# A change to a kernel

A Trainium2 kernel in raw Bass. Each change is traced through the code before it is run; then its result is given, and at the end why.

## The inputs

From the reference program:

~~~python
kernel_name = 'mk_hybrid_d1_jaxref_r8_b0eea7'
~~~

The reference program's inputs, by name, type and shape:

~~~text
L0_attn_a_x: float32 [4, 1024, 128]
L0_attn_a_Wv: float32 [128, 256]
L0_attn_a_bv: float32 [256]
L0_attn_a_Wg: float32 [128, 256]
L0_attn_a_bg: float32 [256]
L0_attn_a_Win: float32 [128, 128]
L0_attn_a_bin_: float32 [128]
L0_attn_a_Wout: float32 [256, 128]
L0_attn_a_bout: float32 [128]
L0_attn_a_g_qq: float32 [128]
L0_attn_a_b_qq: float32 [128]
L0_attn_a_g_qk: float32 [128]
L0_attn_a_b_qk: float32 [128]
L0_attn_a_g_lq: float32 [128]
L0_attn_a_b_lq: float32 [128]
L0_attn_a_g_lk: float32 [128]
L0_attn_a_b_lk: float32 [128]
L0_attn_b_q_w: float32 [16, 64, 128]
L0_attn_b_q_b: float32 [16, 1, 64]
L0_attn_b_k_w: float32 [16, 64, 128]
L0_attn_b_k_b: float32 [16, 1, 64]
L0_attn_b_v_w: float32 [16, 64, 128]
L0_attn_b_v_b: float32 [16, 1, 64]
L0_attn_b_l_w: float32 [128, 1024]
L0_attn_b_l_b: float32 [1, 128]
L0_ffn_Wr: float32 [128, 8]
L0_ffn_W1: float32 [8, 128, 512]
L0_ffn_b1: float32 [8, 512]
L0_ffn_W2: float32 [8, 512, 128]
L0_ffn_b2: float32 [8, 128]
~~~

## The kernel

This version passes the check below. Parts that the changes do not touch are left out, as marked.

~~~python
from contextlib import ExitStack
import concourse.bass as bass
from concourse import mybir
F32 = mybir.dt.float32
F32R = mybir.dt.float32r
BF16 = mybir.dt.bfloat16
U32 = mybir.dt.uint32
I32 = mybir.dt.int32
ALU = mybir.AluOpType
ACT = mybir.ActivationFunctionType
X_AXIS = mybir.AxisListType.X
P = 128
B = 4
S = 1024
T = S // P
HALF = 512
GROUP = 32
INNER = 256
EH = INNER // P
# ... lines 20 to 32 left out
def bass_hybrid(nc, x, wv, bv, wg, win, wout, bout, cols_a, wr, w1, b1, w2, b2, wqkv, bqk, bvv, wl, bl, out):
    with ExitStack() as keep:
        def sb(name, shape, dt=F32, stack=keep):
            return stack.enter_context(nc.sbuf_tensor(name, shape, dt))
        def sem(name):
            return keep.enter_context(nc.semaphore(name))
        bank = keep.enter_context(nc.psum_tensor("bank", [P, 8, HALF], F32))
# ... lines 40 to 60 left out
        before = sb("before", [P, P], BF16)
# ... lines 62 to 81 left out
        a_split = sem("a_split")
        c_bias = sem("c_bias")
        consts = sem("consts")
        magic_set = sem("magic_set")
        pool_step = sem("pool_step")
        dve_step = sem("dve_step")
        zeroed = sem("zeroed")
        la_xhat, la_tr, la_xT, la_hi, la_lo = (sem(n) for n in ("la_xhat", "la_tr", "la_xT", "la_hi", "la_lo"))
        lf_xhat, lf_tr, lf_xT = (sem(n) for n in ("lf_xhat", "lf_tr", "lf_xT"))
        la_rstd, lf_rstd = sem("la_rstd"), sem("lf_rstd")
        a_bias, a_lq = sem("a_bias"), sem("a_lq")
        a_xproj, a_gproj, a_vproj, a_lktr = sem("a_xproj"), sem("a_gproj"), sem("a_vproj"), sem("a_lktr")
        a_sq, a_sl, a_kv, a_o, a_out = sem("a_sq"), sem("a_sl"), sem("a_kv"), sem("a_o"), sem("a_out")
        a_xs, a_gs, a_v, a_lkt, a_usq = sem("a_xs"), sem("a_gs"), sem("a_v"), sem("a_lkt"), sem("a_usq")
        a_feat, a_vbias, a_u, a_at = sem("a_feat"), sem("a_vbias"), sem("a_u"), sem("a_at")
        a_state, a_gated, a_res = sem("a_state"), sem("a_gated"), sem("a_res")
        f_lg, f_pos, f_str, f_h, f_y, f_ytr = (sem(n) for n in ("f_lg", "f_pos", "f_str", "f_h", "f_y", "f_ytr"))
        f_sub, f_exp, f_m, f_idx = sem("f_sub"), sem("f_exp"), sem("f_m"), sem("f_idx")
        f_kept = sem("f_kept")
        f_plc = sem("f_plc")
        f_xs, f_ha, f_ya, f_ys = (sem(n) for n in ("f_xs", "f_ha", "f_ya", "f_ys"))
        f_sc, f_ld, f_st, f_comb = (sem(n) for n in ("f_sc", "f_ld", "f_st", "f_comb"))
        f_ga = [sem("f_ga0"), sem("f_ga1")]
# ... lines 105 to 110 stand in the diff
        c_ctx = [sem("c_ctx0"), sem("c_ctx1")]
        c_out, c_res = sem("c_out"), sem("c_res")
        m_xhat, m_tr, m_xT = (sem(n) for n in ("m_xhat", "m_tr", "m_xT"))
        g_full, g_free, g_xhat, g_exp, g_chosen, g_idx = (sem(n) for n in ("g_full", "g_free", "g_xhat", "g_exp", "g_chosen", "g_idx"))
        g_sc, g_ld, g_st, g_comb = (sem(n) for n in ("g_sc", "g_ld", "g_st", "g_comb"))
        g_ga = [sem("g_ga0"), sem("g_ga1")]
        t_hi, t_lo, t_oh = sem("t_hi"), sem("t_lo"), sem("t_oh")
        t_own, t_ld, t_w, t_sum, t_res = (sem(n) for n in ("t_own", "t_ld", "t_w", "t_sum", "t_res"))
        t_rows, t_ahi, t_alo = sem("t_rows"), sem("t_ahi"), sem("t_alo")
        stored = sem("stored")
        waits = sem("waits")
        def hold(engine, s, value):
            engine.wait_ge(s, value)
            engine.sem_inc(waits, 1)
        class Steps:
            def __init__(self, engine, s):
                self.engine, self.sem, self.n = engine, s, 0
            def wait(self):
                self.engine.wait_ge(self.sem, self.n)
            def done(self, ins):
                self.n = self.n + 1
                ins.then_inc(self.sem, 1)
            def then(self, ins):
                self.done(ins)
                self.wait()
        per_row = {
            a_xproj: 2, a_gproj: 4, a_vproj: 4, a_lktr: 2, a_sq: 2, a_sl: 2, a_kv: 4, a_o: 4, a_out: 2,
            a_xs: 2, a_gs: 4, a_v: 4, a_lkt: 2, a_usq: 2, a_feat: 3, a_lq: 1, a_vbias: 4, a_u: 2, a_at: 2, a_state: T - 1,
            a_gated: 4, a_res: 2,
# ... lines 140 to 144 left out
        def shift_vector(v, step, c0, done, n=T):
# ... lines 146 to 162 left out
        def xhat_scalar(c0, b, xh, half, done):
            for t in range(4 * half, 4 * half + 4):
# ... lines 165 to 167 left out
        def a_rows_scalar(a, row):
# ... lines 169 to 173 left out
            for half in range(2):
                xhat_scalar(N_MAIN[row], row, xhat, half, la_xhat)
        def route_norm_scalar(a, k):
# ... lines 177 to 181 left out
            for half in range(2):
                xhat_scalar(N_ROUTE, k, route_rows(k), half, lf_xhat)
        def last_norm_vector(v, step):
# ... lines 185 to 189 left out
            for half in range(2):
                xhat_vector(v, 0, k, xhat_r, half, lf_xhat)
# ... lines 192 to 197 left out
        def xT_scalar(a, row, bk):
            for h in range(2):
                c = slice(h * HALF, (h + 1) * HALF)
# ... lines 201 to 203 left out
                nc.scalar.activation(xT_hi[:, c], xT[:, c], ACT.Copy).then_inc(la_hi, 1)
        def xT_lo_vector(v, row):
            for h in range(2):
                c = slice(h * HALF, (h + 1) * HALF)
                v.wait_ge(la_hi, 2 * row + h + 1)
                nc.vector.tensor_tensor(xT_lo[:, c], xT[:, c], xT_hi[:, c].bitcast(F32), ALU.subtract).then_inc(la_lo, 1)
        def half_turned(xh, half, bk):
            for t in range(4):
                ins = nc.tensor.transpose(bank[:, bk, t * P:(t + 1) * P], xh[:, 4 * half + t, :], ident[:])
# ... lines 213 to 221 left out
        def route_turn_scalar(a, k, bk):
            for h in range(2):
                a.wait_ge(lf_tr, 2 * k + h + 1)
                nc.scalar.activation(xT_r[:, h * HALF:(h + 1) * HALF], bank[:, bk + h, :], ACT.Copy).then_inc(lf_xT, 1)
        def cols(i, n=P):
            return slice(i * n, (i + 1) * n)
# ... lines 228 to 250 left out
        POS_A, POS_F = (5, HALF - T * E), (1, 0)
# ... lines 252 to 259 left out
        def positions(pe, m, at):
            pe.wait_ge(f_m, m + 1)
            bk, c = at
            flat = bank[:, bk, c:c + T * E]
            pos = flat.rearrange("p (t e) -> p t e", e=E)
            nc.tensor.matmul(flat, before[:], chosen[:].rearrange("p t e -> p (t e)"), start=True, stop=False)
            for t in range(T - 1):
                ins = nc.tensor.matmul(pos[:, t + 1:T, :], ones[:], chosen[:, t:t + 1, :].to_broadcast([P, T - 1 - t, E]),
                                       start=False, stop=(t == T - 2))
            ins.then_inc(f_pos, 1)
        def slots_tensor(pe, m, src, places):
            pe.wait_ge(f_ld, 16 * (m + 1))
            for bk, lo, hi in places:
# ... lines 273 to 277 left out
        def slots_ahead_tensor(pe, m, src, places):
            pe.wait_ge(f_ld, 16 * (m + 1))
            for bk, lo, hi in places:
# ... lines 281 to 294 left out
        def experts_tensor(pe, m, beside, residual=None, turned=TR, begun=False, following=None):
# ... lines 296 to 325 left out
            if following is not None:
# ... lines 327 to 329 left out
            for bk, lo, hi in turned if following is None else TR_AHEAD:
# ... lines 331 to 333 left out
        def first_batch_tensor(pe):
            def beside(e):
                if e == 1:
                    positions(pe, 3, POS_F)
                if e == E - 1:
                    pe.wait_ge(f_kept, 3)
# ... lines 340 to 357 left out
        def first_norm_scalar(a):
            def beside(e):
                if e == E:
                    for h in range(2):
                        c = slice(h * HALF, (h + 1) * HALF)
# ... lines 363 to 368 left out
        def slots_scalar(a, m, places):
            for i, (bk, lo, hi) in enumerate(places):
# ... lines 371 to 377 left out
        def slots_back_scalar(a, m, places, kept_st=None):
            if kept_st:
                a.wait_ge(f_st, kept_st)
            for i, (bk, lo, hi) in enumerate(places):
# ... lines 382 to 443 left out
        def kept_vector(v, step, m, at):
# ... lines 445 to 450 left out
            nc.vector.tensor_scalar(tmp[:], pos, float(CAP - 1), None, ALU.min).then_inc(f_kept, 1)
        def place_gpsimd(p, step, m):
            b = m - 1
            p.wait_ge(f_kept, m)
# ... lines 455 to 501 left out
        def scatter_in_attention(p, m, next_row=None):
            r = m + 2
            hold(p, f_idx, m + 1)
            hold(p, a_vproj, 4 * r + 4)
# ... lines 506 to 516 left out
            for k in range(4):
                hold(p, a_o, 4 * r + k + 1)
                scatter(p, m, [7 + k])
                if k == 1 and next_row is not None:
# ... lines 521 to 524 left out
        def scatter_in_next(p, m):
# ... lines 526 to 528 left out
            for k in range(2):
                hold(p, a_gproj, 4 * r + 2 * k + 2)
# ... lines 531 to 549 left out
        def store_slots(sp, m, b):
            hold(sp, f_ys, 3 * (m + 1))
            sp.dma_start(yslots[bass.ds(b * SLOTS, SLOTS), :].rearrange("(i p) c -> p i c", p=P), slots_sb[:]).then_inc(f_st, 16)
        stage_a = ExitStack()
        xhat_r1 = sb("xhat_r1", [P, T, P], stack=stage_a)
        xT_hi, xT_lo = (sb(n, [P, S], F32R, stack=stage_a) for n in ("xT_hi", "xT_lo"))
        wa_sb = sb("wa_sb", [P, P + 2 * INNER], stack=stage_a)
        wa_hi, wa_lo = (sb(n, [P, P + 2 * INNER], F32R, stack=stage_a) for n in ("wa_hi", "wa_lo"))
        WG, WVA = P, P + INNER
        wout_sb = sb("wout_sb", [P, EH, P], stack=stage_a)
        bv_sb = sb("bv_sb", [P, INNER], stack=stage_a)
        ca = sb("ca", [P, 11], stack=stage_a)
        m_quad = sb("m_quad", [P, P], stack=stage_a)
        m_lin = sb("m_lin", [P, P], stack=stage_a)
        base = sb("base", [P, S], stack=stage_a)
        qqT, qkT, lqT, lkT = (sb(n, [P, S], stack=stage_a) for n in ("qqT", "qkT", "lqT", "lkT"))
        gateT = sb("gateT", [P, EH, S], stack=stage_a)
        vact = sb("vact", [P, T, INNER], stack=stage_a)
        lk = sb("lk", [P, T, P], stack=stage_a)
        relu_m = sb("relu_m", [P, S], stack=stage_a)
        attnT = sb("attnT", [P, S], stack=stage_a)
        state = sb("state", [P, T, INNER], stack=stage_a)
        V_BANK = [6, 7, 0, 1]
        KV_BANK = [6, 6, 7, 7, 4, 4, 5]
        slots2, slots3 = (buf[:].rearrange("p t c -> p (t c)")[:, 0:SLOTS].rearrange("p (i c) -> p i c", c=P) for buf in (vact, state))
        def a_tensor(pe, row, route=None, places=None, turn=False, slots=None):
            r = row + 1
            for h in range(2):
                pe.wait_ge(la_hi, 2 * row + h + 1)
                x_hi, x_lo, o = xT_hi[:, cols(h, HALF)], xT_lo[:, cols(h, HALF)], bank[:, 1 - h, :]
                nc.tensor.matmul(o, wa_hi[:, 0:P], x_hi, start=True, stop=False)
# ... lines 581 to 619 stand in the diff
                                       start=True, stop=True)
                if t % 4 == 3:
                    ins.then_inc(a_sq, 1)
            pe.wait_ge(a_lq, r + 1)
            pe.wait_ge(a_vbias, 4 * r + 4)
            for t in range(T):
                ins = nc.tensor.matmul(bank[:, t // 4, cols(t % 4)], lkT[:, cols(t)], lqT[:, cols(t)],
                                       start=True, stop=True)
                if t % 4 == 3:
                    ins.then_inc(a_sl, 1)
            pe.wait_ge(a_v, 4 * r + 4)
            pe.wait_ge(a_lkt, 2 * r + 2)
            for t in range(T - 1):
                ins = nc.tensor.matmul(bank[:, KV_BANK[t], cols(t % 2, INNER)], lk[:, t, :], vact[:, t, :],
                                       start=True, stop=True)
                if t % 2 or t == T - 2:
                    ins.then_inc(a_kv, 1)
            pe.wait_ge(a_at, 2 * r + 2)
            for e in range(EH):
                for t in range(T):
                    o = bank[:, (2 if e == 0 else 0) + t // 4, cols(t % 4)]
                    ins = nc.tensor.matmul(o, vact[:, t, cols(e)], attnT[:, cols(t)], start=True, stop=(t == 0))
                    if t > 0:
# ... lines 643 to 646 left out
                        ins.then_inc(a_o, 1)
                if e == 0 and route is not None:
                    route_turn_tensor(pe, route, LN_BESIDE)
            if turn:
                pe.wait_ge(a_gated, 4 * r + 2)
                a_turn_tensor(pe, row + 1, LN_NEXT)
            if route is not None:
                pe.wait_ge(load_r, 16)
                logits_tensor(pe, route, 5)
            if slots is not None:
                pe.wait_ge(a_state, 7 * (r + 1))
                pe.wait_ge(a_gated, 4 * r + 2)
                slots_tensor(pe, slots, slots_sb, TR)
            pe.wait_ge(a_gated, 4 * r + 4)
            for t in range(T):
                for e in range(EH):
                    ins = nc.tensor.matmul(bank[:, 6 + t // 4, cols(t % 4)], gateT[:, e, cols(t)], wout_sb[:, e, :],
                                           start=(e == 0), stop=(e == EH - 1))
                if t % 4 == 3:
                    ins.then_inc(a_out, 1)
        def a_scalar(a, row, route=None, turn=False):
            r = row + 1
# ... lines 669 to 677 stand in the diff
            nc.scalar.activation(lqT[:], base[:], ACT.Identity, bias=ca[:, 8:9], scale=ca[:, 7:8]).then_inc(a_lq, 1)
            for k in range(4):
                a.wait_ge(a_vbias, 4 * r + k + 1)
                nc.scalar.activation(vact[:, 2 * k:2 * k + 2, :], vact[:, 2 * k:2 * k + 2, :], ACT.Silu).then_inc(a_v, 1)
            for h in range(2):
                a.wait_ge(a_lktr, 2 * r + h + 1)
                nc.scalar.activation(lk[:, 4 * h:4 * h + 4, :], bank[:, 4 + h, :].rearrange("p (t c) -> p t c", c=P),
                                     ACT.Copy).then_inc(a_lkt, 1)
            for h in range(2):
                a.wait_ge(a_u, 2 * r + h + 1)
                nc.scalar.activation(relu_m[:, cols(h, HALF)], relu_m[:, cols(h, HALF)], ACT.Square).then_inc(a_usq, 1)
            if route is not None:
                route_norm_scalar(a, route)
            if turn:
                a_rows_scalar(a, row + 1)
            if route is not None:
                route_turn_scalar(a, route, LN_BESIDE)
            if turn:
                xT_scalar(a, row + 1, LN_NEXT)
            if route is not None:
                probs_scalar(a, route + 1)
        def a_residual_vector(v, row):
            r = row + 1
            v.wait_ge(a_bias, row + 1)
            for h in range(2):
                v.wait_ge(a_out, 2 * r + h + 1)
                xr = xres[:, row * T + 4 * h:row * T + 4 * h + 4, :]
                nc.vector.tensor_tensor(xr, bank[:, 6 + h, :].rearrange("p (t c) -> p t c", c=P), xr, ALU.add).then_inc(a_res, 1)
            hold(v, a_res, 2 * r + 2)
        def a_vector(v, step, row, route=None, places=None):
# ... lines 708 to 712 left out
            if places is not None:
                kept_vector(v, step, places + 1, POS_A)
            if route is not None:
# ... lines 716 to 720 left out
            for k in range(4):
                v.wait_ge(a_vproj, 4 * r + k + 1)
                nc.vector.tensor_tensor(vact[:, 2 * k:2 * k + 2, :], bank[:, V_BANK[k], :].rearrange("p (t c) -> p t c", c=INNER),
                                        bv_sb[:].unsqueeze(1).to_broadcast([P, 2, INNER]), ALU.add).then_inc(a_vbias, 1)
            if route is not None:
# ... lines 726 to 729 left out
            for h in range(2):
                v.wait_ge(a_sq, 2 * r + h + 1)
                nc.vector.scalar_tensor_tensor(
                    out=relu_m[:, cols(h, HALF)].rearrange("p (t c) -> p t c", c=P),
                    in0=bank[:, 2 + h, :].rearrange("p (t c) -> p t c", c=P), scalar=0.0,
                    in1=m_quad[:].unsqueeze(1).to_broadcast([P, 4, P]), op0=ALU.max, op1=ALU.mult).then_inc(a_u, 1)
            for h in range(2):
                v.wait_ge(a_sl, 2 * r + h + 1)
                step.done(nc.vector.tensor_tensor(
                    attnT[:, cols(h, HALF)].rearrange("p (t c) -> p t c", c=P),
# ... lines 740 to 742 left out
            for h in range(2):
                v.wait_ge(a_usq, 2 * r + h + 1)
                nc.vector.tensor_tensor(attnT[:, cols(h, HALF)], relu_m[:, cols(h, HALF)], attnT[:, cols(h, HALF)],
                                        ALU.add).then_inc(a_at, 1)
            for t in range(1, T):
                v.wait_ge(a_kv, 4 * r + (t + 1) // 2)
                kv = bank[:, KV_BANK[t - 1], cols((t - 1) % 2, INNER)]
# ... lines 750 to 754 left out
            for e in range(EH):
# ... lines 756 to 759 left out
                for h in range(2):
                    v.wait_ge(a_o, 4 * r + 2 * e + h + 1)
                    nc.vector.tensor_tensor(gateT[:, e, cols(h, HALF)], bank[:, (2 if e == 0 else 0) + h, :],
                                            gateT[:, e, cols(h, HALF)], ALU.mult).then_inc(a_gated, 1)
            if row == 0:
                a_stats_vector(v, step, 2)
            if route is not None:
# ... lines 767 to 769 left out
            if route is not None:
# ... lines 771 to 776 left out
        kst = [sb(f"k{i}", [P, S], stack=stage_c) for i in range(2)]
        kst2 = [sb(f"ks{i}", [P, S], stack=stage_c) for i in range(2)]
# ... lines 779 to 790 left out
        FIRST_PJ = (7, 6, 5, 2, 4, 5)
# ... lines 792 to 794 left out
        def rows(h):
            return slice(h * HD, (h + 1) * HD)
# ... lines 797 to 815 left out
        def project(pe, pi, k, bk):
            b, row = pi // PAIRS, pi % PAIRS
            xT_c = xTs[b % 2]
            if pi == 0 and k == 0:
                pe.wait_ge(load_c, 48)
            if pi == 0 and k < 2:
                pe.wait_ge(m_xT, k + 1)
            elif row == 0 and k == 0:
                pe.wait_ge(g_free, chunk_at(b - 1, 29) + 1)
            if k < 4:
                c = (WK, WK, WQ, WQ2)[k]
                for h in range(2):
                    ins = nc.tensor.matmul(bank[rows(h), bk, :], wqkv_sb[:, row, c + h * HD:c + (h + 1) * HD], xT_c[:, cols(k % 2, HALF)],
                                           start=True, stop=True)
            else:
                for t in range(4):
                    for h in range(2):
                        ins = nc.tensor.matmul(bank[rows(h), bk, cols(t)], xT_c[:, cols(8 * (k - 4) + 2 * t + h, HD)],
                                               wqkv_sb[:, row, WV:WV + P], start=True, stop=True)
            ins.then_inc(c_proj, 1)
        def split(g):
            return g not in CHUNK and not (g - 1 in CHUNK and CHUNK[g - 1][1] in ("lg", "pos"))
        def pj_bank(g):
            if split(g):
                return bank[:, PJ[0]:PJ[0] + 2, 0:HALF // 2]
            return bank[:, PJ[0], :].rearrange("p (b c) -> p b c", c=HALF // 2)
        def project_piece(g, r, first, t):
# ... lines 843 to 845 left out
            if k < 4:
                c = (WK, WK, WQ, WQ2)[k]
                n = HALF // 2 if split(g) else HALF
                for h in range(2):
                    ins = nc.tensor.matmul(bank[rows(h), PJ[0] + t, 0:n], wqkv_sb[rows(r), row, c + h * HD:c + (h + 1) * HD],
                                           xT_c[rows(r), k % 2 * HALF + t * n:k % 2 * HALF + (t + 1) * n], start=first, stop=not first)
                return ins
            bk, i, n = (PJ[0] + t // 2, t % 2, 2) if split(g) else (PJ[0], t, 4)
            for h in range(2):
                ins = nc.tensor.matmul(bank[rows(h), bk, cols(i)], xT_c[rows(r), cols(8 * (k - 4) + 2 * t + h, HD)],
                                       wqkv_sb[rows(r), row, WV:WV + P], start=first and i == 0, stop=not first and i == n - 1)
            return ins
        def out_piece(g, r, first, t):
            pi, k = g // T - 1, g % T - 6
            bk, i, n = (PJ[0] + t // 2, t % 2, 2) if split(g) else (PJ[0], t, 4)
            for h in range(2):
                ins = nc.tensor.matmul(bank[rows(h), bk, cols(i)], ctxT[pi % 2][rows(r), cols(8 * k + 2 * t + h, HD)],
                                       wl_sb[rows(r), pi % PAIRS, :], start=first and i == 0, stop=not first and i == n - 1)
# ... lines 864 to 868 left out
        def out_tensor(pe, pi, n, bk):
            if n == 0:
                for half in range(2):
                    pe.wait_ge(c_ctx[half], pi + 1)
            for t in range(4):
                for h in range(2):
                    ins = nc.tensor.matmul(bank[rows(h), bk, cols(t)], ctxT[pi % 2][:, cols(8 * n + 2 * t + h, HD)], wl_sb[:, pi % PAIRS, :],
                                           start=True, stop=True)
            ins.then_inc(c_out, 1)
        def out_vector(v, pi, n, src):
            b = pi // PAIRS
            v.wait_ge(c_out, 2 * pi + n + 1)
            if n == 0:
                v.wait_ge(c_res, 2 * pi)
            xr = xres[:, b * T + 4 * n:b * T + 4 * n + 4, :]
            xr = xr.rearrange("p (b t) c -> p b t c", b=2)
            nc.vector.tensor_tensor(xr, src.rearrange("p b (t c) -> p b t c", c=P), xr, ALU.add).then_inc(c_res, 1)
        def qk_evac(a, pi, k, src):
            row, par = pi % PAIRS, pi % 2
            if pi == 0 and k == 2:
                a.wait_ge(c_bias, 1)
            a.wait_ge(c_proj, 6 * pi + k + 1)
            dst = (kst if k < 2 else qst)[par][:, cols(k % 2, HALF)].rearrange("p (b c) -> p b c", c=HALF // 2)
            c, scale = ((2, 1.0), (2, 1.0), (0, HD ** -0.5), (1, HD ** -0.5))[k]
            nc.scalar.activation(dst, src, ACT.Identity, bias=bqk_sb[:, row, c:c + 1], scale=scale).then_inc(c_hi, 1)
        def v_evac(v, pi, k, src):
            v.wait_ge(c_proj, 6 * pi + k + 1)
            nc.vector.tensor_tensor(vst[pi % 2][:, 4 * (k - 4):4 * (k - 3), :].rearrange("p (b t) c -> p b t c", b=2),
                                    src.rearrange("p b (t c) -> p b t c", c=P),
                                    bvv_sb[:, pi % PAIRS, :].unsqueeze(1).unsqueeze(1).to_broadcast([P, 2, 2, P]), ALU.add).then_inc(c_pev, 1)
        def score_part(pe, g, h, half):
            pi, j = g // T, g % T
# ... lines 901 to 907 stand in the diff
            kk = (kst2 if n else kst)[pi % 2]
            for c in range(2):
                ins = nc.tensor.matmul(bank[rows(c), SC[h][n], :], kk[r, cols(2 * j + c, HD)], qst[pi % 2][r, cols(n, HALF)],
                                       start=True, stop=True)
            if half == 1:
                ins.then_inc(c_qk, 1)
        def scores(pe, g, h):
            for half in range(2):
                score_part(pe, g, h, half)
        def context_part(pe, g, r, n, first):
            j, s = g % T, g % 2
            for h in range(2):
                ins = nc.tensor.matmul(bank[rows(h), CX[n], :], vsc[s][rows(r), rows(h)], prob[g % 3][h][rows(r), cols(n, HALF)],
                                       start=(j == 0 and first), stop=(j == T - 1 and not first))
            return ins
        def context_low(pe, g):
            pi, j = g // T, g % T
            if j > 0:
                pe.wait_ge(c_av, g)
            elif pi > 0:
                pe.wait_ge(c_ctx[0], pi)
            pe.wait_ge(c_vs, g + 1)
# ... lines 930 to 940 left out
        def score_exp(a, g):
# ... lines 942 to 944 left out
            for h in range(2):
                a.wait_ge(c_max, 2 * g + h + 1)
                nc.scalar.activation(prob[g % 3][h][:].rearrange("p (n c) -> p n c", c=HALF), bank[:, SC[h][0]:SC[h][0] + 2, :],
# ... lines 948 to 958 left out
        def ctx_low_vector(v, pi):
# ... lines 960 to 962 left out
            nc.vector.tensor_copy(ctxT[pi % 2][:, cols(0, HALF)], bank[:, CX[0], :]).then_inc(c_ctx[0], 1)
        def ctx_high_scalar(a, pi):
# ... lines 965 to 967 left out
            nc.scalar.activation(ctxT[pi % 2][:, cols(1, HALF)], bank[:, CX[1], :], ACT.Copy).then_inc(c_ctx[1], 1)
        def pj_wait(pe, pi, j):
            if j == 0 and (pi + 1) % PAIRS == 0:
                pe.wait_ge(g_free, chunk_at(pi // PAIRS, 29) + 1)
            if j == 6:
                for half in range(2):
                    pe.wait_ge(c_ctx[half], pi)
            if j == 0 and pi >= 2:
                pe.wait_ge(c_res, 2 * (pi - 1))
            elif j == 0 and pi == 0:
                pe.wait_ge(c_hi, 2)
            elif j == 0:
                pe.wait_ge(c_pev, 2 * (pi + 1))
            elif j < 5:
                pe.wait_ge(c_hi, 4 * (pi + 1) + j)
# ... lines 983 to 1003 left out
        def turned(bk, lo, hi, src, r):
            for t in range(lo, hi):
                for c in range(2):
                    ins = nc.tensor.matmul(bank[rows(c), bk, cols(2 * t + r, HD)], src(t)[rows(r), rows(c)], ident[rows(r), rows(r)],
                                           start=True, stop=True)
            return ins
        def chunk_piece(pe, g, r, first, q):
# ... lines 1011 to 1024 left out
            elif kind == "lg":
                for t in (2 * q, 2 * q + 1):
                    for h in range(2):
                        ins = nc.tensor.matmul(bank[rows(h), bk, t * E:(t + 1) * E], xT_r[rows(r), cols(2 * t + h, HD)], wr_sb[rows(r), :],
                                               start=first and t == 0, stop=not first and t == T - 1)
            elif kind == "pos":
                pos = bank[:, bk, 0:T * E].rearrange("p (t e) -> p t e", e=E)
                if q == 0:
                    for c in range(2):
                        nc.tensor.matmul(bank[rows(c), bk, 0:T * E], before[rows(r), rows(c)],
                                         chosen[rows(r)].rearrange("p t e -> p (t e)"), start=first, stop=False)
                for t in (range(3) if q == 0 else range(3, T - 1)):
                    for c in range(2):
                        ins = nc.tensor.matmul(pos[rows(c), t + 1:T, :], ones[rows(r), rows(c)],
                                               chosen[rows(r), t:t + 1, :].to_broadcast([HD, T - 1 - t, E]),
                                               start=False, stop=not first and t == T - 2)
            elif kind == "up":
                e = i // 2
                for h in range(2):
                    ins = nc.tensor.matmul(bank[rows(h), bk, cols(q, CAP)], w1_sb[rows(r), e, cols(4 * (i % 2) + 2 * q + h, HD)],
                                           xsT[rows(r), cols(e, CAP)], start=first and q == 0, stop=not first and q == 1)
            else:
                for h in range(2):
                    ins = nc.tensor.matmul(bank[rows(h), bk, 0:CAP], w2_sb[rows(r), i, q, rows(h)], hT[rows(r), i % 2, q, :],
# ... lines 1049 to 1051 left out
        def chunk_scalar(a, g):
# ... lines 1053 to 1062 left out
            if kind == "xr":
                nc.scalar.activation(xT_r[:, cols(i, HALF)], src, ACT.Copy).then_inc(g_free, 1)
            elif kind == "ln":
                nc.scalar.activation(xTs[(b + 1) % 2][:, cols(i, HALF)], src, ACT.Copy).then_inc(g_free, 1)
# ... lines 1067 to 1091 left out
        def newton_vector(v, step, c0, rounds, first, n=T):
# ... lines 1093 to 1104 left out
        def xhat_vector(v, c0, b, xh, half, done):
            for t in range(4 * half, 4 * half + 4):
# ... lines 1107 to 1109 left out
        def c_norm_vector(v, step, b, piece):
            c0 = T
            if piece < 2:
                stats_vector(v, step, c0, b, range(4 * piece, 4 * piece + 4))
            elif piece == 2:
                aggr_vector(v, step, c0)
            elif piece == 3:
                newton_vector(v, step, c0, 1, True)
            elif piece == 4:
                newton_vector(v, step, c0, NEWTON - 1, False)
            elif piece < 7:
                if b == 1:
                    v.wait_ge(m_xT, 2)
                elif b > 1:
                    v.wait_ge(g_free, chunk_at(b - 2, 29) + 1)
                xhat_vector(v, c0, b, xhat, piece - 5, m_xhat)
            else:
                xb = xres[:, b * T:(b + 1) * T, :]
                v.wait_ge(m_xhat, 2 * (b + 1))
                step.done(nc.vector.tensor_tensor(xb, xb, bl_sb[:].unsqueeze(1).to_broadcast([P, T, P]), ALU.add))
# ... lines 1130 to 1207 left out
                c = k * T + t
                nc.vector.scalar_tensor_tensor(out=row_of(fb, t), in0=src[:, k, t, :], scalar=wtok_ring[:, fb, c:c + 1], in1=row_of(fb, t),
                                               op0=ALU.mult, op1=ALU.add).then_inc(f_comb, 1)
        COMBINE = {5: (0, 0, 4), 6: (0, 4, 8), 14: (1, 0, 4), 15: (1, 4, 8)}
        COMBINE_0 = {5: (1, 0, 0, 4), 6: (1, 0, 4, 8), 14: (1, 1, 0, 4), 15: (1, 1, 4, 8),
                     31: (2, 0, 0, 4), 32: (2, 0, 4, 8), 33: (2, 1, 0, 4), 34: (2, 1, 4, 8)}
        def side_vector(v, step, g):
            b, s = g // STEPS, g % STEPS
            if b == 0 and s in COMBINE_0:
                fb, k, lo, hi = COMBINE_0[s]
                first_combine_vector(v, step, fb, k, range(lo, hi))
            if b > 0 and s in COMBINE:
                k, lo, hi = COMBINE[s]
                f_combine_vector(v, step, b, k, range(lo, hi))
            if 7 <= s < 14:
                f_norm_vector(v, step, b, s - 7)
            if 16 <= s < 19:
                f_route_vector(v, step, b, s - 16)
            if 20 <= s < 22:
                f_route_vector(v, step, b, s - 17)
            if b < B - 1 and 22 <= s < 29:
                c_norm_vector(v, step, b + 1, s - 22)
# ... lines 1230 to 1244 stand in the diff
                pi, j = g // T, g % T
                pj = pi < NPAIRS - 1 if j < 6 else pi > 0
                last_read = j == 0 and pi > 0
                if pj:
                    halves = halves + 1
                if g < LAST - 1:
                    scores(pe, g + 2, 0)
                context_low(pe, g)
                if not last_read:
                    context_high(pe, g)
                if g < LAST - 1:
                    scores(pe, g + 2, 1)
                if last_read:
                    context_high(pe, g)
                if pj:
                    pj_wait(pe, pi, j)
                if g in CHUNK:
                    chunks = chunks + 1
                    long = CHUNK[g][1] in LONG
                    pieces = 4 if long else 2
                    whole = (1 if j < 4 else 4) if pj else 0
                    chunk_wait(pe, g)
# ... lines 1267 to 1329 left out
            for n in range(2):
                out_tensor(pe, NPAIRS - 1, n, PJ[n])
            slots_tensor(pe, B, slots_sb, TR[:2] + [(0, *TR[2][1:])])
        def c_scalar(a):
            for k in range(4):
                qk_evac(a, 0, k, bank[:, FIRST_PJ[k], :].rearrange("p (b c) -> p b c", c=HALF // 2))
            score_exp(a, 0)
            score_exp(a, 1)
            for g in range(LAST + 1):
                pi, j = g // T, g % T
                if j == 0 and pi > 0:
                    ctx_high_scalar(a, pi - 1)
                if 1 <= j < 5 and pi < NPAIRS - 1:
                    qk_evac(a, pi + 1, j - 1, pj_bank(g - 1))
                if g - 1 in CHUNK and CHUNK[g - 1][1] != "lg":
                    chunk_scalar(a, g - 1)
                if g - 2 in CHUNK and CHUNK[g - 2][1] == "lg":
                    chunk_scalar(a, g - 2)
                if g < LAST - 1:
                    score_exp(a, g + 2)
            ctx_high_scalar(a, NPAIRS - 1)
        def c_vector(v, step):
# ... lines 1352 to 1363 stand in the diff
                pi, j = g // T, g % T
                if g < LAST - 1:
                    score_max(v, g + 2, 0)
                if g < LAST:
                    scale_v(v, step, g + 1)
                if g < LAST - 1:
                    score_max(v, g + 2, 1)
                side_vector(v, step, g)
                if j in (4, 5) and pi < NPAIRS - 1:
                    v_evac(v, pi + 1, j, pj_bank(g))
                if j == T - 1:
                    ctx_low_vector(v, pi)
                if j >= 6 and pi > 0:
                    out_vector(v, pi - 1, j - 6, pj_bank(g))
            for n in range(2):
                out_vector(v, NPAIRS - 1, n, bank[:, PJ[n], :].rearrange("p (b c) -> p b c", c=HALF // 2))
            hold(v, c_res, 2 * NPAIRS)
        def k_swap(sp, pi):
            hold(sp, c_hi, 4 * pi + 2)
            for h in range(2):
                sp.dma_start(kst2[pi % 2][rows(1 - h), :], kst[pi % 2][rows(h), :]).then_inc(c_dup[h], 16)
# ... lines 1385 to 1392 stand in the diff
                    k_swap(sp, pi + 1)
                fb = (b - 1) % B
                slots = slice(fb * SLOTS, (fb + 1) * SLOTS)
                if s == 31:
                    if b == 0:
                        hold(sp, f_st, 16 * B)
                    else:
                        hold(sp, g_st, 16 * b)
                    hold(sp, g_sc, 256 * (b + 1))
                    sp.dma_start(slots_sb[:], xslots[slots, :].rearrange("(i p) c -> p i c", p=P)).then_inc(g_ld if b < B - 1 else f_ld, 16)
                if s == 63 and b < B - 1:
                    hold(sp, g_free, chunk_at(b, 62) + 1)
                    sp.dma_start(yslots[slots, :].rearrange("(i p) c -> p i c", p=P), slots_sb[:]).then_inc(g_st, 16)
                if s == 17 and b >= 2:
                    hold(sp, g_comb, 2 * T * b)
                    store_out(sp, b - 2)
        def paced(p, g):
            hold(p, c_qk, 2 * min(g + 3, LAST + 1))
        def first_gathers(p):
            for fb, dst, done, g0 in ((1, yg, f_ga, 1), (2, yg2, f_gb, 9)):
                hold(p, f_comb, 2 * T * 2)
                hold(p, f_st, 16 * (fb + 2))
                for k in range(2):
# ... lines 1416 to 1486 left out
        def spread_vector(v, step, m, b):
# ... lines 1488 to 1490 left out
            nc.vector.tensor_scalar(tmp[:], pos, float(CAP - 1), None, ALU.min).then_inc(f_kept, 1)
            step.then(nc.vector.tensor_tensor(key[:], oh[:, 0], oh[:, 1], ALU.add))
            step.then(nc.vector.tensor_tensor(kept_e[:], keepmat[:], key[:], ALU.mult))
            v.wait_ge(f_kept, B)
# ... lines 1495 to 1576 left out
        def spread_tensor(pe, m):
            pe.wait_ge(t_lo, 2)
            for t in range(T):
                pe.wait_ge(t_oh, t + 1)
                for bk, lo, hi in SPREAD:
                    for part in (xh_hi, xh_lo):
                        ins = nc.tensor.matmul(bank[:, bk, 0:(hi - lo) * P], part[:, t, :],
                                               oh_t[t][:, lo * P:hi * P],
                                               start=(t == 0 and part is xh_hi), stop=(t == T - 1 and part is xh_lo))
                    if t == T - 1:
                        ins.then_inc(f_str, 1)
        def last_norm_tensor(pe):
            def beside(e):
# ... lines 1590 to 1593 left out
                if e == 5:
                    positions(pe, B, POS_F)
# ... lines 1596 to 1606 left out
        def _(sp):
# ... lines 1608 to 1610 left out
            for dst, src in ((wa_sb[:, 0:P], win), (wa_sb[:, WG:WVA], wg), (wa_sb[:, WVA:], wv)):
                sp.dma_start(dst, src).then_inc(load_w, 16)
            sp.dma_start(ca[:], cols_a).then_inc(load_a, 16)
            sp.dma_start(bout_sb[:], bout.partition_broadcast(P)).then_inc(load_a, 16)
            sp.dma_start(bv_sb[:], bv.partition_broadcast(P)).then_inc(load_a, 16)
            sp.dma_start(wout_sb[:], wout.rearrange("(e p) c -> p e c", p=P)).then_inc(load_a, 16)
            sp.dma_start(xres[:, T:, :], xv[:, T:, :]).then_inc(load_x, 16)
            sp.dma_start(wr_sb[:], wr).then_inc(load_r, 16)
            sp.dma_start(bl_sb[:], bl.partition_broadcast(P)).then_inc(load_f, 16)
            sp.dma_start(b1_sb[:], b1).then_inc(load_f, 16)
            sp.dma_start(b2_sb[:], b2).then_inc(load_f, 16)
            sp.dma_start(wl_sb[:], wl).then_inc(load_f, 16)
            sp.wait_ge(zeroed, ZEROED)
            sp.dma_start(w1_sb[:], w1.rearrange("e p h -> p e h")).then_inc(load_f, 16)
            sp.dma_start(w2_sb[:], w2.rearrange("e (c p) n -> p e c n", p=P)).then_inc(load_f, 16)
            sp.dma_start(wqkv_sb[:], wqkv).then_inc(load_c, 16)
            sp.dma_start(bqk_sb[:], bqk).then_inc(load_c, 16)
            sp.dma_start(bvv_sb[:], bvv.partition_broadcast(P)).then_inc(load_c, 16)
            load_slots(sp, 1, 0)
            hold(sp, a_res, 2 * (B + 1))
            for m, dst in ((2, slots2), (3, slots3)):
                if m == 3:
                    store_slots(sp, 1, 0)
                hold(sp, f_sc, 256 * m)
# ... lines 1635 to 1641 stand in the diff
            sp.dma_start(slot_owner[:], owners[(B - 1) * SLOTS:B * SLOTS, :].rearrange("(i p) c -> p i c", p=P)).then_inc(t_ld, 16)
            for h in range(2):
                hold(sp, t_res, 2 * (h + 1))
                r = slice((B - 1) * S + h * HALF, (B - 1) * S + (h + 1) * HALF)
                sp.dma_start(out[r, :].rearrange("(t p) c -> p t c", p=P),
                             xres[:, (B - 1) * T + 4 * h:(B - 1) * T + 4 * h + 4, :]).then_inc(stored, 16)
            for h in range(2):
                hold(sp, g_comb, 2 * T * B - 4 * (1 - h))
                r = slice((B - 2) * S + h * HALF, (B - 2) * S + (h + 1) * HALF)
                sp.dma_start(out[r, :].rearrange("(t p) c -> p t c", p=P),
                             xres[:, (B - 2) * T + 4 * h:(B - 2) * T + 4 * h + 4, :]).then_inc(stored, 16)
            sp.wait_ge(stored, 16 * (B + 2))
        @block.gpsimd
        def _(p):
            step = Steps(p, pool_step)
            nc.gpsimd.memset(magic[:], 0x5f3759df).then_inc(magic_set, 1)
            nc.gpsimd.memset(warm[:], 0.0).then_inc(magic_set, 1)
            step.done(nc.gpsimd.memset(xhat_r[:], 0.0))
            step.done(nc.gpsimd.memset(ident[:], 1.0))
            step.done(nc.gpsimd.memset(before[:], 1.0))
            step.done(nc.gpsimd.memset(ones[:], 1.0))
            step.done(nc.gpsimd.memset(m_quad[:], 0.0))
            step.done(nc.gpsimd.memset(m_lin[:], 0.0))
# ... lines 1665 to 1673 left out
            for g in range(P // GROUP):
                r = slice(g * GROUP, (g + 1) * GROUP)
                step.then(nc.gpsimd.memset(m_quad[r, r], float(INNER) ** -0.5))
# ... lines 1677 to 1685 left out
            nc.gpsimd.tensor_tensor(wa_lo[:], wa_sb[:], wa_hi[:].bitcast(F32), ALU.subtract).then_inc(a_split, 1)
# ... lines 1687 to 1714 left out
        def _(a):
# ... lines 1716 to 1718 left out
            nc.scalar.activation(wa_hi[:], wa_sb[:], ACT.Copy).then_inc(a_split, 1)
# ... lines 1720 to 1737 left out
        def _(v):
# ... lines 1739 to 1745 left out
            for half in range(2):
                xhat_vector(v, N_MAIN[0], 0, xhat, half, la_xhat)
# ... lines 1748 to 1754 left out
            v.wait_ge(f_kept, 3)
# ... lines 1756 to 1758 left out
            for piece in range(2, 7):
                c_norm_vector(v, step, 0, piece)
# ... lines 1761 to 1772 left out
        def _(pe):
# ... lines 1774 to 1782 left out
            experts_tensor(pe, 1, first_batch_tensor(pe), (a_res, 10), following=slots2)
# ... lines 1784 to 1791 left out
def kernel(**inputs):
# ... lines 1793 to 1799 left out
    cols_a = np.stack([*attn("bg").reshape(EH, P), attn("bin_")] +
# ... lines 1801 to 1822 left out
~~~

## The check

Each version is built for the chip and then run in the instruction-level simulator with its race detector on. The run must end, and the outputs must be finite and agree with the reference within bounds. A version can fail by a data race, a semaphore race, a deadlock, NaN or inf, wrong values, a read of memory that it has not written, or a refusal by the build. The simulator fills memory that was never written with NaN and refuses most reads of bytes that still belong to an earlier tile.

## Change 1, to the kernel above

~~~diff
--- before.py
+++ after.py
@@ -105,6 +105,7 @@
         f_gq = [sem(f"f_gq{q}") for q in range(4)]
         f_gb = [sem("f_gb0"), sem("f_gb1")]
         c_dup = [sem("c_dup0"), sem("c_dup1")]
+        c_first = [sem("c_first0"), sem("c_first1")]
         c_proj, c_hi, c_pev = (sem(n) for n in ("c_proj", "c_hi", "c_pev"))
         c_low, c_high, c_phalf, g_half = sem("c_low"), sem("c_high"), sem("c_phalf"), sem("g_half")
         c_qk, c_max, c_exp, c_vs, c_av = (sem(n) for n in ("c_qk", "c_max", "c_exp", "c_vs", "c_av"))
@@ -581,39 +582,33 @@
                 nc.tensor.matmul(o, wa_lo[:, 0:P], x_hi, start=False, stop=False)
                 pe.wait_ge(la_lo, 2 * row + h + 1)
                 nc.tensor.matmul(o, wa_hi[:, 0:P], x_lo, start=False, stop=True).then_inc(a_xproj, 1)
-            def gate(e):
+            if places is not None:
+                positions(pe, places + 1, POS_A)
+                pe.wait_ge(f_kept, places + 1)
+            for e in range(EH):
                 c = slice(WG + e * P, WG + (e + 1) * P)
                 for h in range(2):
                     x_hi, x_lo, o = xT_hi[:, cols(h, HALF)], xT_lo[:, cols(h, HALF)], bank[:, 4 - 2 * e + h, :]
                     nc.tensor.matmul(o, wa_hi[:, c], x_hi, start=True, stop=False)
                     nc.tensor.matmul(o, wa_lo[:, c], x_hi, start=False, stop=False)
                     nc.tensor.matmul(o, wa_hi[:, c], x_lo, start=False, stop=True).then_inc(a_gproj, 1)
-            def values(half):
-                if half == 0:
-                    pe.wait_ge(a_res, 2 * r)
-                else:
+            pe.wait_ge(a_res, 2 * r)
+            for t in range(T):
+                if t == 4:
                     pe.wait_ge(a_xs, 2 * r + 2)
-                for t in range(4 * half, 4 * half + 4):
-                    x_hi, x_lo, o = xT_hi[:, cols(t)], xT_lo[:, cols(t)], bank[:, V_BANK[t // 2], cols(t % 2, INNER)]
-                    nc.tensor.matmul(o, x_hi, wa_hi[:, WVA:], start=True, stop=False)
-                    nc.tensor.matmul(o, x_hi, wa_lo[:, WVA:], start=False, stop=False)
-                    ins = nc.tensor.matmul(o, x_lo, wa_hi[:, WVA:], start=False, stop=True)
-                    if t % 2:
-                        ins.then_inc(a_vproj, 1)
-            gate(1)
-            if places is not None:
-                positions(pe, places + 1, POS_A)
-            values(0)
-            if places is not None:
-                pe.wait_ge(f_kept, places + 1)
-            gate(0)
-            values(1)
-            pe.wait_ge(a_gs, 4 * r + 4)
+                x_hi, x_lo, o = xT_hi[:, cols(t)], xT_lo[:, cols(t)], bank[:, V_BANK[t // 2], cols(t % 2, INNER)]
+                nc.tensor.matmul(o, x_hi, wa_hi[:, WVA:], start=True, stop=False)
+                nc.tensor.matmul(o, x_hi, wa_lo[:, WVA:], start=False, stop=False)
+                ins = nc.tensor.matmul(o, x_lo, wa_hi[:, WVA:], start=False, stop=True)
+                if t % 2:
+                    ins.then_inc(a_vproj, 1)
+            pe.wait_ge(a_gs, 4 * r + 2)
             pe.wait_ge(a_feat, 3 * r + 1)
             for t in range(T):
                 ins = nc.tensor.transpose(bank[:, 4 + t // 4, cols(t % 4)], lkT[:, cols(t)], ident[:])
                 if t % 4 == 3:
                     ins.then_inc(a_lktr, 1)
+            pe.wait_ge(a_gs, 4 * r + 4)
             pe.wait_ge(a_feat, 3 * r + 3)
             for t in range(T):
                 ins = nc.tensor.matmul(bank[:, 2 + t // 4, cols(t % 4)], qkT[:, cols(t)], qqT[:, cols(t)],
@@ -669,9 +664,9 @@
             for h in range(2):
                 a.wait_ge(a_xproj, 2 * r + h + 1)
                 nc.scalar.activation(base[:, cols(h, HALF)], bank[:, 1 - h, :], ACT.Silu, bias=ca[:, 2:3]).then_inc(a_xs, 1)
-            for n, e in enumerate((1, 0)):
+            for e in range(EH):
                 for h in range(2):
-                    a.wait_ge(a_gproj, 4 * r + 2 * n + h + 1)
+                    a.wait_ge(a_gproj, 4 * r + 2 * e + h + 1)
                     nc.scalar.activation(gateT[:, e, cols(h, HALF)], bank[:, 4 - 2 * e + h, :], ACT.Silu,
                                          bias=ca[:, e:e + 1]).then_inc(a_gs, 1)
             a.wait_ge(a_xs, 2 * r + 2)
@@ -901,7 +896,12 @@
             if half == 0 and j == 0:
                 if h == 0:
                     pe.wait_ge(c_hi, 4 * (pi + 1))
-                pe.wait_ge(c_dup[h], 16 * (pi + 1))
+                if pi == 0:
+                    pe.wait_ge(c_first[h], 16)
+                else:
+                    pe.wait_ge(c_dup[h], 16 * (pi + 1))
+            if half == 0 and g == T // 2:
+                pe.wait_ge(c_dup[h], 16)
             if half == 0 and g > 0:
                 pe.wait_ge(c_exp, 2 * g + h - 1)
             r, n = rows(half), (h + half) % 2
@@ -1230,15 +1230,16 @@
             if b < B - 1 and s == 30:
                 c_norm_vector(v, step, b + 1, 7)
         def c_tensor(pe):
-            for k in range(6):
+            for k in range(4):
                 if k == 3:
                     pe.wait_ge(f_ys, 3 * B)
-                if k == 5:
-                    pe.wait_ge(c_hi, 3)
                 project(pe, 0, k, FIRST_PJ[k])
-            for g in range(2):
-                for h in range(2):
-                    scores(pe, g, h)
+            for h in range(2):
+                scores(pe, 0, h)
+            for k in range(4, 6):
+                project(pe, 0, k, FIRST_PJ[k])
+            for h in range(2):
+                scores(pe, 1, h)
             pe.wait_ge(c_pev, 2)
             halves = chunks = 0
             for g in range(LAST + 1):
@@ -1352,12 +1353,11 @@
             v.wait_ge(load_c, 48)
             bq = bqk_sb[:, :, 0:2]
             nc.vector.tensor_scalar(bq, bq, HD ** -0.5, None, ALU.mult).then_inc(c_bias, 1)
-            for k in range(4, 6):
-                v_evac(v, 0, k, bank[:, FIRST_PJ[k], :].rearrange("p (b c) -> p b c", c=HALF // 2))
+            c_norm_vector(v, step, 0, 7)
             for h in range(2):
                 score_max(v, 0, h)
-            c_norm_vector(v, step, 0, 7)
-            for h in range(2):
+            for h in range(2):
+                v_evac(v, 0, 4 + h, bank[:, FIRST_PJ[4 + h], :].rearrange("p (b c) -> p b c", c=HALF // 2))
                 score_max(v, 1, h)
             scale_v(v, step, 0)
             for g in range(LAST + 1):
@@ -1385,8 +1385,14 @@
         def store_out(sp, b):
             sp.dma_start(out[b * S:(b + 1) * S, :].rearrange("(t p) c -> p t c", p=P),
                          xres[:, b * T:(b + 1) * T, :]).then_inc(stored, 16)
+        def first_swap(sp):
+            for half, done in enumerate((c_first, c_dup)):
+                hold(sp, c_hi, 1 + half)
+                for h in range(2):
+                    sp.dma_start(kst2[0][rows(1 - h), cols(half, HALF)], kst[0][rows(h), cols(half, HALF)]).then_inc(done[h], 16)
         def c_sync(sp):
-            k_swap(sp, 0)
+            first_swap(sp)
+            store_slots(sp, 3, 2)
             for g in range(LAST + 1):
                 b, s, pi, j = g // STEPS, g % STEPS, g // T, g % T
                 if j == 2 and pi < NPAIRS - 1:
@@ -1635,7 +1641,6 @@
                 hold(sp, f_ld, 16 * m)
                 sp.dma_start(dst, xslots[(m - 1) * SLOTS:m * SLOTS, :].rearrange("(i p) c -> p i c", p=P)).then_inc(f_ld, 16)
             store_slots(sp, 2, 1)
-            store_slots(sp, 3, 2)
             c_sync(sp)
             store_slots(sp, B, B - 2)
             hold(sp, t_own, 256)
~~~

### Trace

1. Inventory of the diff.
- New semaphores `c_first[0..1]`.
- `a_tensor`: `positions` (bank 5) and the `f_kept` wait move ahead of both gates. The gates run e=0 (banks 4,5), then e=1 (banks 2,3), then values (banks 6,7,0,1). The transposes wait `a_gs` 4r+2 and qk waits 4r+4.
- `a_scalar`: gate evacuation in order e=0,1.
- `score_part`: pair 0 waits `c_first[h]` at j=0, and `c_dup[h]` 16 at g=4.
- `c_tensor`: scores(0) between projections 3 and 4; the `c_hi` 3 wait is gone.
- `c_vector`: `c_norm_vector(...,7)` first, `v_evac` interleaved with `score_max(1,h)`.
- `first_swap` replaces `k_swap(sp,0)`, and `store_slots(sp,3,2)` moves behind it.

2. Gate order. Does each evacuation match its producer? PE increments `a_gproj` as 4r+1, 4r+2 for banks 4,5 and 4r+3, 4r+4 for banks 2,3. Scalar waits `4 * r + 2 * e + h + 1` and reads `4 - 2 * e + h`: e=0 gives +1,+2 on 4,5; e=1 gives +3,+4 on 2,3. The counts agree.

3. Bank reuse after the gates. Transposes into 4,5 wait `a_gs` 4r+2, which is the e=0 pair. Matmuls into 2,3 wait `a_gs` 4r+4. Values into 6,7 wait `a_res` 2r, those into 0,1 wait `a_xs` 2r+2. lq/lk matmuls into 0,1 wait `a_vbias` 4r+4. All the readers precede their overwriters.

4. Can gate 0 hit positions still being read in bank 5? It is issued behind `pe.wait_ge(f_kept, places + 1)`, and the printed last op of `kept_vector`, which takes `pos`, carries `f_kept`. Old logits there are consumed before `f_m`, on which `positions` waits. The previous row's KV contents of 4,5 are read by Vector before `a_gated` 4r+4, already awaited by PE. The calls with their `places` are left out. The m indices (`scatter_in_attention` r = m+2, `positions` 3 beside the first batch) are consistent with every routed row but the last being followed by one with `places`. No fault is shown.

5. Could the earlier `f_kept` wait stall? `kept_vector` precedes `vbias` on Vector, and `f_pos` comes from matmuls PE has already issued. `scatter_in_next` holds `a_gproj` 4r+2 and 4r+4. The second already lay behind `f_kept`; now the first does too. Lines 708 to 712 and 445 to 450 are left out, and nothing printed closes a cycle.

6. First projections. `FIRST_PJ = (7, 6, 5, 2, 4, 5)`: k=5 overwrites bank 5 of k=2. Is the removed `c_hi` 3 wait replaced? scores(0,0) does `pe.wait_ge(c_hi, 4 * (pi + 1))` = 4 before projection 5 is issued. This is stronger than 3, so it closes. Banks 7,6,2 are also evacuated then. `f_ys` 3B still stands at k=3, ahead of scores.

7. Vector and PE startup. PE: scores(0,0), scores(0,1) give `c_qk` 1,2; projections 4,5 give `c_proj` 5,6; scores(1,h) need `c_exp` 1 and 2. Vector: `score_max(0,*)`, evac 4 (`c_proj` 5), `score_max(1,0)`, evac 5, `score_max(1,1)`. Scalar's exp(0) needs `c_max` 1,2, which Vector supplies without evac 4. PE's `c_pev` 2 wait is behind both scores(1). No cycle forms. `c_norm_vector(...,7)` waits `m_xhat` 2, so the xhat reads of the batch-0 rows are done before the bias add.

8. `store_slots(sp,3,2)` holds `f_ys` 12 and reads `slots_sb`. `first_swap` needs only `c_hi` 1 and 2, from projections 0 and 1, which stand before PE's `f_ys` wait. The reload of `slots_sb` at s=31 holds `f_st` 64. The move closes.

9. Split swap contents. Half 0 copies columns 0..511 of `kst[0]` into the opposite rows of `kst2[0]`, +16 on `c_first[h]`. Half 1 copies 512..1023, +16 on `c_dup[h]`. scores(g) read columns `cols(2*j+c, HD)`: j=0 reads 0..127, j=3 reads 384..511, j=4 reads 512..639, j=7 reads 896..1023. Row direction: h=0 uses kst2 rows(1), filled by h=0; h=1 uses rows(0), filled by h=1. The waits at j=0 and g=4 cover the right columns in value.

10. Is `c_dup[h] >= 16` at g=4 met only by the first pair's copy? The next incrementer is `k_swap(sp, 1)`: at SP's g=2 it holds `c_hi` 4·1+2 = 6, then issues DMAs with `.then_inc(c_dup[h], 16)`. `c_hi` 6 comes from `qk_evac(a, 1, 1, ...)`, first in Scalar's iteration g=2, waiting `c_proj` 6+1+1 = 8. Projection k=1 of pair 1 belongs to PE's iteration g=1 (`pj_bank(g - 1)`).

11. PE's wait for g=4 is in `scores(pe, g + 2, 0)` of iteration g=2, after scores(3,*) and the projection of iteration 1. Hence the chain to the second increment is: PE iteration 1 projection, Scalar evac, `c_hi` 6, SP k_swap(1). It passes no wait on `c_dup`. PE may be anywhere before its `c_dup` 16 waits; for h=1 the wait is later still, after context work. The piece-issue lines of that loop are left out, but its printed order puts `pj_wait` and the projection after scores(g+2,1).

12. Does something else prove the half-1 copies finished before k_swap(1)? SP holds `f_ys` 12 after issuing them, and then only `c_hi` 6. The queue is no help: the Trainium skill's DMA page (Bandwidth & Descriptors) says two DMAs through the same engine are not ordered, that completion is not FIFO per issuer, and that two DMAs in flight sharing one semaphore let a threshold be met by the later one's partial increments. At `c_dup[h]` the half-1 copy of pair 0 and the pair-1 copy can both be outstanding, and 16 can be a mixture.

13. Before the change, the first copy was awaited at scores(0,h), before any pair-1 projection, so k_swap(1) was ordered behind that wait. For later pairs the j=0 wait of pair pi likewise precedes pair pi+1's projections. Moving only the first wait to g=4 breaks that separation. The kernel elsewhere holds `f_ld` 16*m on SP before adding the next 16, the same discipline.

14. Weighing: the bank and gate reorderings close, startup has no cycle, and the swapped columns are right. The one open place is the `c_dup[h]` 16 wait at g=4, reachable by increments of two unordered DMAs. That lack of ordering is in the dependency graph whatever the timing. A data hazard on `kst2[0]` follows from it, but the semaphore fault is its source. The forecast is a semaphore race report.

Verdict before the run: it fails with a semaphore race (chance of passing: 13 in 100).

### Result

The version failed with a semaphore race.

~~~text
SemaphoreRace: SP (I-109) increments semaphore 177:c_dup0 from 16 to 32 and is not ordered after PE (I-9506)'s wait for it >= 16, which can be met by SP (I-102) (incremented it to 16) and also by this update: on hardware the wait may pass after either.
~~~

## Trying a fix

Steps 10 to 13 found it: PE (I-9506) is the `g == T // 2` wait, SP (I-102) the half-1 copy, SP (I-109) the `k_swap(sp, 1)` copy. A repair must order the second increment after the first; `c_dup1` needs it too, so `k_swap` holds each count.

~~~diff
--- before.py
+++ after.py
@@ -1382,4 +1382,5 @@
             hold(sp, c_hi, 4 * pi + 2)
             for h in range(2):
+                hold(sp, c_dup[h], 16 * pi)
                 sp.dma_start(kst2[pi % 2][rows(1 - h), :], kst[pi % 2][rows(h), :]).then_inc(c_dup[h], 16)
         def store_out(sp, b):
~~~

Before pair pi, `c_dup[h]` has received exactly pi increments of 16, so the new hold asks for a reachable count and waits only on SP's own earlier copies: no cycle. The increment to 32 then follows the one to 16, so PE's wait for 16 can no longer be met by a mixture. The remaining risk is a second fault behind the first, most likely in bank 4 or 5 under the earlier gate, whose other users are partly left out. Chance of passing: 82 in 100.

The patched version passed the check.

The run confirms the repair in the simulator; the patched version was not run on a chip. It cures the fault. What it gives up is the overlap of the half-1 copy of pair 0 with the swap of pair 1. For later pairs the hold adds no new order, since PE's j=0 wait already precedes the next pair's projections. A hold for 16 on each `c_dup[h]` at the end of `first_swap`, ahead of the store there, would give the same order (not run). The "must" before the run was too strict: a second increment ordered after PE's wait would be safe too.

## Why change 1 failed

Where the counted increments are those of DMAs, as here, a wait for at least a count tolerates a further increment only if that increment is ordered after the wait, or after the increments that the wait counted; the message's closing words apply this rule. Before the change, the first `c_dup[h]` wait stood in `scores(0, h)`, ahead of every pair-1 projection.

On a chip PE could then read columns 512..1023 of `kst2[0]` before they land (not run).

The trace in hindsight. The forecast of a semaphore race was right. Steps 10 to 12 decided it, and step 13 correctly named the old protection. Step 11 leaned partly on left-out lines, and the message bears out that the second increment is not ordered behind the wait. Steps 4 and 5 leaned partly on left-out lines too; the pass of the patched version, which keeps the gate reordering, the new startup order and the moved `store_slots(sp, 3, 2)`, settles those doubts for the simulator only. The `kst2[0]` hazard named in step 14 has the same source, and the hold in `k_swap` removes it.

To carry over. When a wait for a count is moved later, as here for one part of a split copy, check that every next increment of its semaphore is still ordered behind the moved wait, or behind the increments which that wait counts; otherwise the wait may be met by an increment that it was not meant to count.
